# A change to a kernel

A Trainium2 kernel in Tile for eight cores. Each change is traced through the code before it is run; then its result is given, and at the end why.

## The reference

~~~python
import numpy as np
import jax
import jax.numpy as jnp
def _softmax(x, axis=-1):
    return jax.nn.softmax(x, axis=axis)
def _gelu(x):
    return jax.nn.gelu(x, approximate=True)
def _silu(x):
    return jax.nn.silu(x)
def _sigmoid(x):
    return jax.nn.sigmoid(x)
def _layernorm(x, axis=-1, eps=1e-05):
    m = jnp.mean(x, axis=axis, keepdims=True)
    v = jnp.var(x, axis=axis, keepdims=True)
    return (x - m) / jnp.sqrt(v + eps)
def _scatter_add(tgt, idx, src, axis=0):
    return tgt.at[idx].add(src)
def _segment_sum(src, seg, n):
    return jax.ops.segment_sum(src, seg, n)
kernel_name = 'mk_seq_preln_d1_jaxref_r8_adc419'
def setup_float32(seed: int=0):
    np.random.seed(seed)
    _w = jnp.asarray
    def _L0_attn_setup():
        import jax, jax.numpy as jnp
        import numpy as np
        key = jax.random.key(0)
        B, L, d_model, d_state, expand = (2, 256, 128, 16, 2)
        d_inner = expand * d_model
        ks = jax.random.split(key, 8)
        s = lambda k, shape, scale: jax.random.normal(k, shape, dtype=jnp.float32) * scale
        x = s(ks[0], (B, L, d_model), 1.0)
        W_in = s(ks[1], (d_model, 2 * d_inner), 0.02)
        W_delta = s(ks[2], (d_inner, d_inner), 0.02)
        b_delta = s(ks[3], (d_inner,), 0.02)
        W_B = s(ks[4], (d_inner, d_state), 0.02)
        W_C = s(ks[5], (d_inner, d_state), 0.02)
        A_log = jnp.log(jnp.broadcast_to(jnp.arange(1, d_state + 1, dtype=jnp.float32), (d_inner, d_state)))
        D_param = jnp.ones((d_inner,), dtype=jnp.float32)
        W_out = s(ks[6], (d_inner, d_model), 0.02)
        return dict(x=x, W_in=W_in, W_delta=W_delta, b_delta=b_delta, W_B=W_B, W_C=W_C, A_log=A_log, D_param=D_param, W_out=W_out)
    _L0_attn_in = _L0_attn_setup()
    def _L0_ffn_setup():
        import jax, jax.numpy as jnp
        import numpy as np
        E, K = (8, 4)
        B, S, D = (4, 128, 128)
        H = D * 2 * 4 // 3
        def _swiglu(u, w1, w2, w3):
            h = jnp.einsum('...d,hd->...h', u, w1)
            v = jnp.einsum('...d,hd->...h', u, w2)
            return jnp.einsum('...h,dh->...d', jax.nn.sigmoid(h) * h * v, w3)
        key = jax.random.key(0)
        ks = jax.random.split(key, 9)
        std = 0.02
        return {'x': jax.random.normal(ks[0], (B, S, D), jnp.float32), 'Wg': jax.random.normal(ks[1], (E, D), jnp.float32) * std, 'routing_bias': jnp.zeros((E,), jnp.float32), 'W1': jax.random.normal(ks[2], (E, H, D), jnp.float32) * std, 'W2': jax.random.normal(ks[3], (E, H, D), jnp.float32) * std, 'W3': jax.random.normal(ks[4], (E, D, H), jnp.float32) * std, 'Ws1': jax.random.normal(ks[5], (H, D), jnp.float32) * std, 'Ws2': jax.random.normal(ks[6], (H, D), jnp.float32) * std, 'Ws3': jax.random.normal(ks[7], (D, H), jnp.float32) * std}
    _L0_ffn_in = _L0_ffn_setup()
    _d = {'L0_attn_x': _L0_attn_in['x'], 'L0_attn_W_in': _L0_attn_in['W_in'], 'L0_attn_W_delta': _L0_attn_in['W_delta'], 'L0_attn_b_delta': _L0_attn_in['b_delta'], 'L0_attn_W_B': _L0_attn_in['W_B'], 'L0_attn_W_C': _L0_attn_in['W_C'], 'L0_attn_A_log': _L0_attn_in['A_log'], 'L0_attn_D_param': _L0_attn_in['D_param'], 'L0_attn_W_out': _L0_attn_in['W_out'], 'L0_ffn_Wg': _L0_ffn_in['Wg'], 'L0_ffn_routing_bias': _L0_ffn_in['routing_bias'], 'L0_ffn_W1': _L0_ffn_in['W1'], 'L0_ffn_W2': _L0_ffn_in['W2'], 'L0_ffn_W3': _L0_ffn_in['W3'], 'L0_ffn_Ws1': _L0_ffn_in['Ws1'], 'L0_ffn_Ws2': _L0_ffn_in['Ws2'], 'L0_ffn_Ws3': _L0_ffn_in['Ws3']}
    _x0 = _d['L0_attn_x']
    _d['L0_attn_x'] = jax.random.normal(jax.random.fold_in(jax.random.key(0), 1), (32, 256, 128), dtype=_x0.dtype)
    del _x0
    return _d
def reference_float32(L0_attn_x, L0_attn_W_in, L0_attn_W_delta, L0_attn_b_delta, L0_attn_W_B, L0_attn_W_C, L0_attn_A_log, L0_attn_D_param, L0_attn_W_out, L0_ffn_Wg, L0_ffn_routing_bias, L0_ffn_W1, L0_ffn_W2, L0_ffn_W3, L0_ffn_Ws1, L0_ffn_Ws2, L0_ffn_Ws3):
    def _L0_attn_ref(x, W_in, W_delta, b_delta, W_B, W_C, A_log, D_param, W_out):
        import jax, jax.numpy as jnp
        import numpy as np
        d_inner = W_delta.shape[0]
        x_and_res = x @ W_in
        u, res = (x_and_res[..., :d_inner], x_and_res[..., d_inner:])
        u = jax.nn.silu(u)
        delta = jax.nn.softplus(u @ W_delta + b_delta)
        Bm = u @ W_B
        Cm = u @ W_C
        A = -jnp.exp(A_log)
        def step(h, inp):
            d_t, B_t, C_t, u_t = inp
            dA = jnp.exp(d_t[..., None] * A)
            h = dA * h + d_t[..., None] * B_t[:, None, :] * u_t[..., None]
            y_t = jnp.einsum('bdn,bn->bd', h, C_t)
            return (h, y_t)
        Bsz = x.shape[0]
        h0 = jnp.zeros((Bsz, d_inner, A.shape[1]), dtype=x.dtype)
        xs = (jnp.swapaxes(delta, 0, 1), jnp.swapaxes(Bm, 0, 1), jnp.swapaxes(Cm, 0, 1), jnp.swapaxes(u, 0, 1))
        _, ys = jax.lax.scan(step, h0, xs)
        y = jnp.swapaxes(ys, 0, 1) + u * D_param
        y = y * jax.nn.silu(res)
        return y @ W_out
    def _L0_ffn_ref(x, Wg, routing_bias, W1, W2, W3, Ws1, Ws2, Ws3):
        import jax, jax.numpy as jnp
        import numpy as np
        E, K = (8, 4)
        B, S, D = (4, 128, 128)
        H = D * 2 * 4 // 3
        def _swiglu(u, w1, w2, w3):
            h = jnp.einsum('...d,hd->...h', u, w1)
            v = jnp.einsum('...d,hd->...h', u, w2)
            return jnp.einsum('...h,dh->...d', jax.nn.sigmoid(h) * h * v, w3)
        gate = jnp.einsum('bsd,ed->bse', x, Wg) + routing_bias
        _, top_idx = jax.lax.top_k(gate, K)
        mask = jax.nn.one_hot(top_idx, E, dtype=gate.dtype).sum(-2)
        masked_gate = jnp.where(mask > 0, gate, -jnp.inf)
        probs = jax.nn.softmax(masked_gate, axis=-1)
        weights = probs * mask
        out = _swiglu(x, Ws1, Ws2, Ws3)
        h1 = jnp.einsum('bsd,ehd->ebsh', x, W1)
        h2 = jnp.einsum('bsd,ehd->ebsh', x, W2)
        eo = jnp.einsum('ebsh,edh->ebsd', jax.nn.sigmoid(h1) * h1 * h2, W3)
        out = out + jnp.einsum('ebsd,bse->bsd', eo, weights)
        return out
    x = L0_attn_x
    x = x + _L0_attn_ref(_layernorm(x, axis=-1), L0_attn_W_in, L0_attn_W_delta, L0_attn_b_delta, L0_attn_W_B, L0_attn_W_C, L0_attn_A_log, L0_attn_D_param, L0_attn_W_out)
    x = x + _L0_ffn_ref(_layernorm(x, axis=-1), L0_ffn_Wg, L0_ffn_routing_bias, L0_ffn_W1, L0_ffn_W2, L0_ffn_W3, L0_ffn_Ws1, L0_ffn_Ws2, L0_ffn_Ws3)
    return x
_drawn_inputs = setup_float32
def setup_float32(seed=0):
    import zlib
    import numpy as np
    out = dict(_drawn_inputs(seed))
    spreads = {'L0_attn_D_param': (1.0, 0.6), 'L0_ffn_routing_bias': (0.0, 2.0)}
    factors = {'L0_attn_W_in': 8.0,
     'L0_attn_W_delta': 8.0,
     'L0_attn_b_delta': 8.0,
     'L0_attn_W_B': 8.0,
     'L0_attn_W_C': 8.0,
     'L0_attn_A_log': 8.0,
     'L0_attn_W_out': 8.0,
     'L0_ffn_Wg': 37.81,
     'L0_ffn_W1': 35.015,
     'L0_ffn_W2': 31.429,
     'L0_ffn_W3': 31.298,
     'L0_ffn_Ws1': 39.49,
     'L0_ffn_Ws2': 38.112,
     'L0_ffn_Ws3': 35.633}
    for name, (base, spread) in spreads.items():
        noise = np.random.default_rng([zlib.crc32(name.encode()), seed]).standard_normal(out[name].shape)
        drawn = base * np.exp(spread * noise) if base else spread * noise
        out[name] = jnp.asarray(drawn.astype(out[name].dtype))
    for name, factor in factors.items():
        out[name] = (out[name] * factor).astype(out[name].dtype)
    return out
def setup_inputs():
    return {k: jnp.asarray(v).astype(jnp.bfloat16) for k, v in setup_float32(0).items()}
def reference(**inputs):
    out = reference_float32(**{k: v.astype(jnp.float32) for k, v in inputs.items()})
    return jax.tree.map(lambda v: v.astype(jnp.bfloat16), out)
~~~

## The kernel

This version passes the check below.

~~~python
from contextlib import ExitStack
from concourse import mybir
import concourse.bass as bass
from concourse.masks import make_identity
A = mybir.AluOpType
F = mybir.ActivationFunctionType
BF = mybir.dt.bfloat16
F32 = mybir.dt.float32
FR = mybir.dt.float32r
T = 256
W = 512
N = 16
H = 341
E = 8
HN = (128, 128, 85)
AXES = ("core_a", "core_b", "hbm")
def input_shard_spec():
    s = (AXES, None, None)
    return {"L0_attn_x": s, "L0_ffn_W1": s, "L0_ffn_W2": s, "L0_ffn_W3": s}
def kernel(tc, ins, outs):
    nc = tc.nc
    V, S, P, G, Q = nc.vector, nc.scalar, nc.tensor, nc.gpsimd, nc.sync
    out = outs[0][:, :, :]
    ins = {k: v[tuple(slice(None) for _ in v.shape)] for k, v in ins.items()}
    x = ins["L0_attn_x"]
    with ExitStack() as st:
        en = st.enter_context
        cst = en(tc.sbuf_pool(name="const", bufs=1))
        w1 = en(tc.sbuf_pool(name="w1", bufs=1))
        w2 = en(tc.sbuf_pool(name="w2", bufs=2))
        w3 = en(tc.sbuf_pool(name="w3", bufs=3))
        w4 = en(tc.sbuf_pool(name="w4", bufs=4))
        w6 = en(tc.sbuf_pool(name="w6", bufs=6))
        dr = en(tc.tile_pool(name="dr", bufs=1, space=bass.MemoryType.DRAM))
        pd = en(tc.psum_pool(name="pd", bufs=2))
        py = en(tc.psum_pool(name="py", bufs=1))
        ph = en(tc.psum_pool(name="ph", bufs=3))
        po = en(tc.psum_pool(name="po", bufs=1))
        en(tc.manual_schedule(engines={mybir.EngineType.Activation, mybir.EngineType.PE, mybir.EngineType.DVE, mybir.EngineType.Pool}))
        wall = cst.tile([128, 8, 9 * 128], BF, name="wall")
        every = [dr.tile([128, 8, 512], BF, name=f"every{p}") for p in range(2)]
        cc = en(tc.collective(replica_groups=[list(range(8))], shared_outs=[wall[:], every[0][:, :, :], every[1][:, :, :]], sems=3))
        x_sb = cst.tile([128, 4, 2, 128], BF, name="x_sb")
        winb = cst.tile([128, 512], BF, name="winb")
        alog = cst.tile([128, 2, N], BF, name="alog")
        wdel = cst.tile([128, 2, 256], FR, name="wdel")
        wb = cst.tile([128, 2, N], FR, name="wb")
        wc = cst.tile([128, 2, N], FR, name="wc")
        bdf = cst.tile([128, 2], F32, name="bdf")
        dpf = cst.tile([128, 2], F32, name="dpf")
        wout = cst.tile([128, 2, 128], BF, name="wout")
        wg = cst.tile([8, 128], BF, name="wg")
        rb = cst.tile([128, E], BF, name="rb")
        xv = x.rearrange("b (p c) d -> p b c d", c=2)
        Q.dma_start(out=x_sb[:, 0:2], in_=xv[:, 0:2])
        S.dma_start(out=winb[:], in_=ins["L0_attn_W_in"])
        Q.dma_start(out=alog[:], in_=ins["L0_attn_A_log"].rearrange("(k p) n -> p k n", p=128))
        Q.dma_start(out=x_sb[:, 2:4], in_=xv[:, 2:4])
        ident = cst.tile([128, 128], BF, name="ident")
        make_identity(nc, ident[:])
        G.dma_start(out=wdel[:], in_=ins["L0_attn_W_delta"].rearrange("(k p) n -> p k n", p=128))
        G.dma_start(out=wb[:], in_=ins["L0_attn_W_B"].rearrange("(k p) n -> p k n", p=128))
        G.dma_start(out=wc[:], in_=ins["L0_attn_W_C"].rearrange("(k p) n -> p k n", p=128))
        with nc.allow_non_contiguous_dma(reason="small"):
            G.dma_start(out=bdf[:], in_=ins["L0_attn_b_delta"].rearrange("(k p) -> p k", p=128))
            G.dma_start(out=dpf[:], in_=ins["L0_attn_D_param"].rearrange("(k p) -> p k", p=128))
        raws = []
        for sfx in ("W", "Ws"):
            r1 = cst.tile([128, 3, 128], BF, name="r1" + sfx)
            r2 = cst.tile([128, 3, 128], BF, name="r2" + sfx)
            r3 = cst.tile([128, H], BF, name="r3" + sfx)
            g1, g2, g3 = [ins[f"L0_ffn_W{i}"][0] if sfx == "W" else ins[f"L0_ffn_Ws{i}"] for i in (1, 2, 3)]
            for r, g in ((r1, g1), (r2, g2)):
                Q.dma_start(out=r[:, 0:2, :], in_=g[0:256, :].rearrange("(j p) d -> p j d", p=128))
                Q.dma_start(out=r[0:85, 2, :], in_=g[256:341, :])
            Q.dma_start(out=r3[:], in_=g3)
            raws.append((r1, r2, r3))
        Q.dma_start(out=wout[:], in_=ins["L0_attn_W_out"].rearrange("(k p) n -> p k n", p=128))
        Q.dma_start(out=wg[:], in_=ins["L0_ffn_Wg"])
        Q.dma_start(out=rb[:], in_=ins["L0_ffn_routing_bias"].unsqueeze(0).broadcast_to([128, E]))
        mhalf = cst.tile([128, 8], F32, name="mhalf")
        G.memset(mhalf[:], -0.5)
        identR = cst.tile([128, 128], FR, name="identR")
        V.tensor_copy(identR[:], ident[:])
        win = cst.tile([128, 512], FR, name="win")
        V.tensor_scalar(win[:], winb[:], 0.5, None, A.mult)
        af = cst.tile([128, 2, N], F32, name="af")
        S.activation(af[:], alog[:], F.Exp)
        V.tensor_scalar(af[:], af[:], -1.0, None, A.mult)
        ND = 12
        dAs = [cst.tile([128, 2, T], F32, name=f"dA{i}") for i in range(ND)]
        for t in dAs:
            G.memset(t[:, :, 0:1], 0.0)
        def layernorm(xin, dst, tg):
            sts = w2.tile([128, 4, 6], F32, tag="st" + tg, name="sts")
            mv = w2.tile([128, 4, 2], F32, tag="mv" + tg, name="mv")
            for c in range(4):
                V.bn_stats(sts[:, c, :], xin[:, c, :])
            for c in range(4):
                V.bn_aggr(mv[:, c, :], sts[:, c, :])
            rs = w2.tile([128, 4], F32, tag="rs" + tg, name="rs")
            G.tensor_scalar(rs[:], mv[:, :, 1], 1e-5, None, A.add)
            G.tensor_tensor(rs[:], rs[:], mhalf[:, 0:4], A.pow)
            yield
            yield
            for c in range(4):
                V.tensor_scalar(dst[:, c, :], xin[:, c, :], mv[:, c, 0:1], rs[:, c:c + 1], A.subtract, A.mult)
        uT = [cst.tile([128, 2, W], FR, name=f"uT{p}") for p in range(2)]
        rT = [cst.tile([128, 2, W], BF, name=f"rT{p}") for p in range(2)]
        xnT = [cst.tile([128, W], FR, name=f"xnT{p}") for p in range(2)]
        def hbank(dt=F32, n=512):
            return ph.tile([128, n], dt, tag="h", name="hb")
        def norm1(p):
            xn = w1.tile([128, 4, 128], FR, name="xn")
            yield from layernorm(x_sb[:, 2 * p:2 * p + 2].rearrange("p b c d -> p (b c) d"), xn, "a")
            pt = hbank(FR)
            for c in range(4):
                P.transpose(pt[:, c * 128:(c + 1) * 128], xn[:, c, :], identR[:])
            yield
            V.tensor_copy(xnT[p][:].rearrange("d (b p c) -> d b c p", b=2, c=2), pt[:].rearrange("d (b c p) -> d b c p", b=2, c=2))
            yield
        def inproj(p, col, k):
            pu = hbank()
            P.matmul(pu[:], lhsT=win[:, col + k * 128:col + (k + 1) * 128], rhs=xnT[p][:], start=True, stop=True)
            return pu
        def gated_tanh(p, dst, col):
            for k in range(2):
                pu = inproj(p, col, k)
                th = w2.tile([128, W], F32, name="th")
                S.activation(th[:], pu[:], F.Tanh)
                yield
                V.scalar_tensor_tensor(dst[p][:, k, :], th[:], 1.0, pu[:], A.add, A.mult)
                yield
        dl = [None, None]
        duT = [None, None]
        btok = [None, None]
        du = [None, None]
        cdr = dr.tile([2, N, W], F32, name="cdr")
        def delta_act(p):
            dl[p] = w1.tile([128, 2, W], F32, tag=f"dl{p}", name="dl")
            for m in range(2):
                pdl = hbank()
                for k in range(2):
                    P.matmul(pdl[:], lhsT=wdel[:, k, m * 128:(m + 1) * 128], rhs=uT[p][:, k, :], start=k == 0, stop=k == 1)
                S.activation(dl[p][:, m, :], pdl[:], F.Softplus, bias=bdf[:, m:m + 1])
        def delta_fin(p):
            du = w1.tile([128, 2, W], FR, name="du")
            duT[p] = w1.tile([128, 4, 256], FR, tag=f"duT{p}", name="duT")
            for m in range(2):
                V.tensor_tensor(du[:, m, :], dl[p][:, m, :], uT[p][:, m, :], A.mult)
                if p:
                    yield
                pt = hbank(FR)
                for c in range(4):
                    P.transpose(pt[:, c * 128:(c + 1) * 128], du[:, m, c * 128:(c + 1) * 128], identR[:])
                if p:
                    yield
                V.tensor_copy(duT[p][:, :, m * 128:(m + 1) * 128], pt[:].rearrange("p (c d) -> p c d", c=4))
                yield
        def bproj(p):
            btok[p] = w1.tile([128, 4, N], F32, tag=f"btok{p}", name="btok")
            pbc = hbank()
            for c in range(4):
                for k in range(2):
                    P.matmul(pbc[:, c * N:(c + 1) * N], lhsT=uT[p][:, k, c * 128:(c + 1) * 128], rhs=wb[:, k, :], start=k == 0, stop=k == 1)
            yield
            V.tensor_copy(btok[p][:], pbc[:, 0:4 * N].rearrange("p (c n) -> p c n", c=4))
        def cproj(p):
            pcc = hbank()
            for k in range(2):
                P.matmul(pcc[0:N, :], lhsT=wc[:, k, :], rhs=uT[p][:, k, :], start=k == 0, stop=k == 1)
            yield
            ctmp = w1.tile([N, W], F32, name="ctmp")
            V.tensor_copy(ctmp[:], pcc[0:N, :])
            Q.dma_start(out=cdr[p], in_=ctmp[:])
        Ds = {}
        Cs = {}
        def makeD(p, q):
            D = w2.tile([128, 4, 4, 128], FR, name="D")
            Ds[p, q] = D
            for c in range(4):
                G.affine_select(out=D[:, c], in_=btok[p][:, c, q * 4:(q + 1) * 4].unsqueeze(2).broadcast_to([128, 4, 128]),
                                compare_op=A.is_equal, fill=0.0, base=0, pattern=[[0, 4], [-1, 128]], channel_multiplier=1)
                yield
        def loadC(p, i):
            C = w6.tile([128, 2, W], F32, name="C")
            Q.dma_start(out=C[:], in_=cdr[p, i * 2:(i + 1) * 2].unsqueeze(0).broadcast_to([128, 2, W]))
            Cs[p, i] = C
        def directC(p, i):
            C = w6.tile([128, 2, W], F32, name="C")
            for n in range(2):
                pc = hbank()
                for k in range(2):
                    P.matmul(pc[:], lhsT=wc[:, k, 2 * i + n:2 * i + n + 1].broadcast_to([128, 128]), rhs=uT[p][:, k, :], start=k == 0, stop=k == 1)
                V.tensor_copy(C[:, n, :], pc[:])
            Cs[p, i] = C
        x1 = [cst.tile([128, 4, 128], F32, name=f"x1{p}") for p in range(2)]
        xn2T = [cst.tile([128, W], BF, name=f"xn2T{p}") for p in range(2)]
        xws = [None, None]
        dAt = {}
        ecnt = [0]
        def exps(p, i):
            dA = dAs[ecnt[0] % ND]
            ecnt[0] += 1
            n, m = i // 2, i % 2
            S.activation(dA[:, :, 1:T], dl[p][:, m, :].rearrange("p (b t) -> p b t", b=2)[:, :, 1:T], F.Exp, scale=af[:, m, n:n + 1])
            dAt[p, i] = dA
        pbs = {}
        def dbu(p, i):
            n, m = i // 2, i % 2
            pb = pd.tile([128, W], F32, name="pb")
            for c in range(4):
                P.matmul(pb[:, c * 128:(c + 1) * 128], lhsT=duT[p][:, c, m * 128:(m + 1) * 128], rhs=Ds[p, n // 4][:, c, n % 4, :], start=True, stop=True)
            pbs[p, i] = pb
        yps = {}
        prs = {}
        def scan(p, i):
            n, m = i // 2, i % 2
            hs = w4.tile([128, W], F32, name="hs")
            pr = w6.tile([128, W], FR, name="pr")
            V.tensor_tensor_scan(hs[:], dAt[p, i][:].rearrange("p b t -> p (b t)"), pbs[p, i][:], 0.0, A.mult, A.add)
            G.tensor_tensor(pr[:], hs[:], Cs[p, n // 2][:, n % 2, :], A.mult)
            prs[p, i] = pr
        def ysum(p, i):
            n, m = i // 2, i % 2
            if n == 0:
                yps[p, m] = py.tile([128, W], F32, tag=f"y{m}", name="yp")
                P.matmul(yps[p, m][:], lhsT=diagd[:, m, :], rhs=uT[p][:, m, :], start=True, stop=False)
            P.matmul(yps[p, m][:], lhsT=identR[:], rhs=prs[p, i][:], start=False, stop=n == N - 1)
        def ssm_loop(p, tasks, ahead, on_step=None):
            YL = 3
            e = max([i for (q, i) in dAt if q == p], default=-1) + 1
            dbu(p, 0)
            for i in range(32):
                while e < min(32, i + ahead(i)):
                    exps(p, e)
                    e += 1
                if i % 8 == 0 and i // 8 + 1 < 4:
                    dgen = makeD(p, i // 8 + 1)
                if i % 2 == 0 and i // 2 + 4 < N // 2 and (p, i // 2 + 4) not in Cs:
                    loadC(p, i // 2 + 4)
                if i + 1 < 32:
                    dbu(p, i + 1)
                if on_step is not None:
                    on_step(i)
                scan(p, i)
                next(dgen, None)
                if i >= YL:
                    ysum(p, i - YL)
                tasks(i)
            for i in range(32 - YL, 32):
                ysum(p, i)
        def post(p):
            yg = w1.tile([128, 2, W], BF, name="yg")
            for m in range(2):
                V.tensor_tensor(yg[:, m, :], yps[p, m][:], rT[p][:, m, :], A.mult)
            yield
            pa = hbank()
            for b in range(2):
                for c in range(2):
                    for m in range(2):
                        P.matmul(pa[:, (2 * b + c) * 128:(2 * b + c + 1) * 128], lhsT=yg[:, m, b * T:(b + 1) * T].rearrange("d (p c) -> d c p", c=2)[:, c, :], rhs=wout[:, m, :], start=m == 0, stop=m == 1)
            yield
            V.tensor_tensor(x1[p][:], pa[:].rearrange("p (c d) -> p c d", c=4), x_sb[:, 2 * p:2 * p + 2].rearrange("p b c d -> p (b c) d"), A.add)
            xn2 = w1.tile([128, 4, 128], BF, name="xn2")
            yield from layernorm(x1[p], xn2, "b")
            yield
            pt = hbank(BF, 1024)
            for c in range(4):
                P.transpose(pt[:, c * 128:(c + 1) * 128], xn2[:, c, :], ident[:])
            yield
            V.tensor_copy(xn2T[p][:], pt[:, 0:W])
            yield
        wts = [None, None]
        def router(p):
            pg = hbank()
            for c in range(4):
                P.matmul(pg[:, c * E:(c + 1) * E], lhsT=xn2T[p][:, c * 128:(c + 1) * 128], rhs=wgT[:], start=True, stop=True)
            yield
            gate = w2.tile([128, 4, E], F32, name="gate")
            V.tensor_tensor(gate[:], pg[:, 0:4 * E].rearrange("p (c e) -> p c e", c=4), rb[:].unsqueeze(1).broadcast_to([128, 4, E]), A.add)
            top = w2.tile([128, 4, 8], F32, name="top")
            mk = w2.tile([128, 4, E], F32, name="mk")
            ex = w2.tile([128, 4, E], F32, name="ex")
            sm = w2.tile([128, 4], F32, name="sm")
            wt = w2.tile([128, 4, E], BF, name="wt")
            for c in range(4):
                V.max(top[:, c, :], gate[:, c, :])
            V.tensor_tensor(ex[:], gate[:], top[:, :, 0:1].broadcast_to([128, 4, E]), A.subtract)
            S.activation(ex[:], ex[:], F.Exp)
            V.tensor_tensor(mk[:], gate[:], top[:, :, 3:4].broadcast_to([128, 4, E]), A.is_ge)
            yield
            V.tensor_tensor(ex[:], ex[:], mk[:], A.mult)
            V.tensor_reduce(sm[:], ex[:], mybir.AxisListType.X, A.add)
            V.reciprocal(sm[:], sm[:])
            V.tensor_tensor(wt[:], ex[:], sm[:].unsqueeze(2).broadcast_to([128, 4, E]), A.mult)
            wts[p] = wt
            xws[p] = w1.tile([128, E, W], BF, tag=f"xw{p}", name="xw")
            yield
        def xw_pe(p, e):
            pw = hbank()
            for c in range(4):
                P.matmul(pw[:, c * 128:(c + 1) * 128], lhsT=wts[p][:, c, e:e + 1].broadcast_to([128, 128]), rhs=ident[:], start=True, stop=True)
            return pw
        def xw_dve(p, e, pw):
            V.tensor_tensor(xws[p][:, e, :], pw[:], xn2T[p][:], A.mult)
        ops = [None, None]
        UN = [(e, j) for e in (8, 0, 1, 2, 3, 4, 5, 6, 7) for j in range(3)]
        h12 = {}
        gts = {}
        def wview(e):
            return (wall[:, e, :] if e < E else shT[:]).rearrange("p (k h) -> p k h", h=128)
        def f_h(p, u, alt=False):
            e, j = UN[u]
            M = HN[j]
            wv = wview(e)
            p1 = pd.tile([128, W], F32, name="pb") if alt else hbank()
            P.matmul(p1[0:M, :], lhsT=wv[:, j, 0:M], rhs=xn2T[p][:], start=True, stop=True)
            p2 = hbank()
            P.matmul(p2[0:M, :], lhsT=wv[:, 3 + j, 0:M], rhs=(xws[p][:, e, :] if e < E else xn2T[p][:]), start=True, stop=True)
            h12[p, u] = (p1, p2)
        sgs = {}
        def f_act(p, u):
            M = HN[UN[u][1]]
            sg = w6.tile([128, W], BF, name="sg")
            S.activation(sg[0:M, :], h12[p, u][0][0:M, :], F.Silu)
            sgs[p, u] = sg
        def f_mul(p, u):
            M = HN[UN[u][1]]
            gt = w6.tile([128, W], BF, name="gt")
            V.tensor_tensor(gt[0:M, :], sgs[p, u][0:M, :], h12[p, u][1][0:M, :], A.mult)
            gts[p, u] = gt
        def f_out(p, u):
            e, j = UN[u]
            M = HN[j]
            if u == 0:
                ops[p] = po.tile([128, 512], F32, name="op")
            for c in range(4):
                P.matmul(ops[p][:, c * 128:(c + 1) * 128], lhsT=gts[p, u][0:M, c * 128:(c + 1) * 128], rhs=wview(e)[0:M, 6 + j, :],
                         start=u == 0 and c == 0, stop=u == len(UN) - 1 and c == 3, skip_group_check=True)
        def finish(p):
            y = w1.tile([128, 4, 128], BF, tag=f"yo{p}", name="y")
            V.tensor_tensor(y[:], ops[p][:].rearrange("p (c d) -> p c d", c=4), x1[p][:], A.add)
            inc = cc.remote_dma_broadcast_einops(every[p][:, :, :], y[:].rearrange("p c d -> p (c d)"), remote_sem=cc.sems[1 + p], repeat="R p f -> S p R f")
            cc.wait_inc(cc.sems[1 + p], inc, acquire=[every[p][:, :, :]])
            for b in range(2):
                Q.dma_start(out=out.rearrange("(r b) (p c) d -> b p r (c d)", r=8, c=2)[2 * p + b], in_=every[p][:, :, b * 256:(b + 1) * 256])
        mine = cst.tile([128, 9 * 128], BF, name="mine")
        shT = cst.tile([128, 9 * 128], BF, name="shT")
        def prep(dst, rr):
            r1, r2, r3 = rr
            G.memset(dst[64:128, 8 * 128:], 0.0)
            G.memset(dst[:, 341:384], 0.0)
            G.memset(dst[:, 384 + 341:768], 0.0)
            for i, r in enumerate((r1, r2)):
                pt = hbank(BF, 1024)
                for j in range(3):
                    P.transpose(pt[:, j * 128:j * 128 + HN[j]], r[0:HN[j], j, :], ident[0:HN[j], 0:HN[j]])
                yield
                V.tensor_copy(dst[:, i * 384:i * 384 + H], pt[:, 0:H])
                yield
            pt = hbank(BF, 1024)
            for j in range(3):
                P.transpose(pt[0:HN[j], j * 128:(j + 1) * 128], r3[:, j * 128:j * 128 + HN[j]], ident[:])
            yield
            V.tensor_copy(dst[:, 768:1024], pt[:, 0:256])
            V.tensor_copy(dst[0:85, 1024:1152], pt[0:85, 256:384])
            yield
        def send_weights():
            inc = cc.remote_dma_broadcast_einops(wall[:], mine[:], remote_sem=cc.sems[0], repeat="R p f -> S p R f")
            cc.wait_inc(cc.sems[0], inc, acquire=[wall[:]])
            yield
        def run(g):
            for _ in g:
                pass
        def chain(*gs):
            for g in gs:
                yield from g
        run(norm1(0))
        run(gated_tanh(0, uT, 0))
        delta_act(0)
        run(bproj(0))
        run(makeD(0, 0))
        run(delta_fin(0))
        directC(0, 0)
        run(cproj(0))
        for i in range(1, 4):
            loadC(0, i)
        diagd = cst.tile([128, 2, 128], FR, name="diagd")
        for k in range(2):
            V.tensor_scalar(diagd[:, k, :], ident[:], dpf[:, k:k + 1], None, A.mult)
        wgT = cst.tile([128, E], BF, name="wgT")
        def gateT():
            pt = hbank(BF, 1024)
            P.transpose(pt[:, 0:E], wg[:], ident[0:8, 0:8])
            yield
            V.tensor_copy(wgT[:], pt[:, 0:E])
            yield
        def phase1_silu():
            for dst, col in ((uT, 0), (rT, 256)):
                for k in range(2):
                    pu = inproj(1, col, k)
                    S.activation(dst[1][:, k, :], pu[:], F.Silu, scale=2.0)
            delta_act(1)
            yield
        def more0():
            yield from gated_tanh(0, rT, 256)
            yield from norm1(1)
            yield from prep(mine, raws[0])
            yield from send_weights()
            yield from bproj(1)
            yield from cproj(1)
            yield
            for i in range(4):
                loadC(1, i)
            yield from delta_fin(1)
            yield from makeD(1, 0)
            yield from gateT()
            yield from prep(shT, raws[1])
        BURST0 = 9
        g0 = more0()
        def tasks0(i):
            if i == BURST0:
                run(phase1_silu())
            next(g0, None)
        ssm_loop(0, tasks0, lambda i: 12 if i <= BURST0 else 8)
        run(g0)
        def more1():
            yield from post(0)
            yield from router(0)
            for e in range(E):
                pw = xw_pe(0, e)
                yield
                xw_dve(0, e, pw)
        g1 = more1()
        fu = [0]
        B1 = {20: 27}
        def tasks1(i):
            next(g1, None)
        ssm_loop(1, tasks1, lambda i: 12)
        run(g1)
        def ffn_run(p, alt, lazy):
            n = len(UN)
            for s in range(n + 3):
                if s < n:
                    f_h(p, s, alt)
                    f_act(p, s)
                if 1 <= s <= n:
                    f_mul(p, s - 1)
                if lazy and s % 3 == 0 and s // 3 < E:
                    xw_dve(p, s // 3, xw_pe(p, s // 3))
                if 2 <= s < n + 2:
                    f_out(p, s - 2)
        ffn_run(0, False, False)
        finish(0)
        run(post(1))
        run(router(1))
        ffn_run(1, True, True)
        finish(1)
~~~

## The check

Each version is built for the chip and then run in the instruction-level simulator with its race detector on. The run must end, and the outputs must be finite and agree with the reference within bounds. A version can fail by a data race, a semaphore race, a deadlock, NaN or inf, wrong values, a read of memory that it has not written, or a refusal by the build. The simulator fills memory that was never written with NaN and refuses most reads of bytes that still belong to an earlier tile. Tile gives a tile its slot at its first write; tiles of one tag take their slots in the order in which the code first writes them, while other ready work may be reordered; a deadlock over slots is found when the kernel is built.

## Change 1, to the kernel above

~~~diff
--- before.py
+++ after.py
@@ -38,8 +38,8 @@
         po = en(tc.psum_pool(name="po", bufs=1))
         en(tc.manual_schedule(engines={mybir.EngineType.Activation, mybir.EngineType.PE, mybir.EngineType.DVE, mybir.EngineType.Pool}))
         wall = cst.tile([128, 8, 9 * 128], BF, name="wall")
-        every = [dr.tile([128, 8, 512], BF, name=f"every{p}") for p in range(2)]
-        cc = en(tc.collective(replica_groups=[list(range(8))], shared_outs=[wall[:], every[0][:, :, :], every[1][:, :, :]], sems=3))
+        every = [dr.tile([8, 128, 256], BF, name=f"every{b}") for b in range(4)]
+        cc = en(tc.collective(replica_groups=[list(range(8))], shared_outs=[wall[:]] + [t[:, :, :] for t in every], sems=5))
         x_sb = cst.tile([128, 4, 2, 128], BF, name="x_sb")
         winb = cst.tile([128, 512], BF, name="winb")
         alog = cst.tile([128, 2, N], BF, name="alog")
@@ -60,10 +60,11 @@
         make_identity(nc, ident[:])
         G.dma_start(out=wdel[:], in_=ins["L0_attn_W_delta"].rearrange("(k p) n -> p k n", p=128))
         G.dma_start(out=wb[:], in_=ins["L0_attn_W_B"].rearrange("(k p) n -> p k n", p=128))
-        G.dma_start(out=wc[:], in_=ins["L0_attn_W_C"].rearrange("(k p) n -> p k n", p=128))
-        with nc.allow_non_contiguous_dma(reason="small"):
-            G.dma_start(out=bdf[:], in_=ins["L0_attn_b_delta"].rearrange("(k p) -> p k", p=128))
-            G.dma_start(out=dpf[:], in_=ins["L0_attn_D_param"].rearrange("(k p) -> p k", p=128))
+        def late_loads():
+            with nc.allow_non_contiguous_dma(reason="small"):
+                G.dma_start(out=bdf[:], in_=ins["L0_attn_b_delta"].rearrange("(k p) -> p k", p=128))
+                G.dma_start(out=wc[:], in_=ins["L0_attn_W_C"].rearrange("(k p) n -> p k n", p=128))
+                G.dma_start(out=dpf[:], in_=ins["L0_attn_D_param"].rearrange("(k p) -> p k", p=128))
         raws = []
         for sfx in ("W", "Ws"):
             r1 = cst.tile([128, 3, 128], BF, name="r1" + sfx)
@@ -79,7 +80,7 @@
         Q.dma_start(out=wg[:], in_=ins["L0_ffn_Wg"])
         Q.dma_start(out=rb[:], in_=ins["L0_ffn_routing_bias"].unsqueeze(0).broadcast_to([128, E]))
         mhalf = cst.tile([128, 8], F32, name="mhalf")
-        G.memset(mhalf[:], -0.5)
+        V.memset(mhalf[:], -0.5)
         identR = cst.tile([128, 128], FR, name="identR")
         V.tensor_copy(identR[:], ident[:])
         win = cst.tile([128, 512], FR, name="win")
@@ -90,7 +91,7 @@
         ND = 12
         dAs = [cst.tile([128, 2, T], F32, name=f"dA{i}") for i in range(ND)]
         for t in dAs:
-            G.memset(t[:, :, 0:1], 0.0)
+            V.memset(t[:, :, 0:1], 0.0)
         def layernorm(xin, dst, tg):
             sts = w2.tile([128, 4, 6], F32, tag="st" + tg, name="sts")
             mv = w2.tile([128, 4, 2], F32, tag="mv" + tg, name="mv")
@@ -136,9 +137,11 @@
         btok = [None, None]
         du = [None, None]
         cdr = dr.tile([2, N, W], F32, name="cdr")
-        def delta_act(p):
+        def delta_act(p, gb=None):
             dl[p] = w1.tile([128, 2, W], F32, tag=f"dl{p}", name="dl")
             for m in range(2):
+                if m == 1 and gb is not None:
+                    next(gb)
                 pdl = hbank()
                 for k in range(2):
                     P.matmul(pdl[:], lhsT=wdel[:, k, m * 128:(m + 1) * 128], rhs=uT[p][:, k, :], start=k == 0, stop=k == 1)
@@ -175,13 +178,17 @@
             Q.dma_start(out=cdr[p], in_=ctmp[:])
         Ds = {}
         Cs = {}
-        def makeD(p, q):
+        def makeD(p, q, parts=1):
             D = w2.tile([128, 4, 4, 128], FR, name="D")
-            Ds[p, q] = D
-            for c in range(4):
-                G.affine_select(out=D[:, c], in_=btok[p][:, c, q * 4:(q + 1) * 4].unsqueeze(2).broadcast_to([128, 4, 128]),
-                                compare_op=A.is_equal, fill=0.0, base=0, pattern=[[0, 4], [-1, 128]], channel_multiplier=1)
-                yield
+            for n in range(4):
+                Ds[p, q * 4 + n] = D
+            k = 4 // parts
+            for h in range(parts):
+                for c in range(4):
+                    n0 = q * 4 + h * k
+                    G.affine_select(out=D[:, c, h * k:(h + 1) * k, :], in_=btok[p][:, c, n0:n0 + k].unsqueeze(2).broadcast_to([128, k, 128]),
+                                    compare_op=A.is_equal, fill=0.0, base=0, pattern=[[0, k], [-1, 128]], channel_multiplier=1)
+                    yield
         def loadC(p, i):
             C = w6.tile([128, 2, W], F32, name="C")
             Q.dma_start(out=C[:], in_=cdr[p, i * 2:(i + 1) * 2].unsqueeze(0).broadcast_to([128, 2, W]))
@@ -192,7 +199,7 @@
                 pc = hbank()
                 for k in range(2):
                     P.matmul(pc[:], lhsT=wc[:, k, 2 * i + n:2 * i + n + 1].broadcast_to([128, 128]), rhs=uT[p][:, k, :], start=k == 0, stop=k == 1)
-                V.tensor_copy(C[:, n, :], pc[:])
+                S.activation(C[:, n, :], pc[:], F.Copy)
             Cs[p, i] = C
         x1 = [cst.tile([128, 4, 128], F32, name=f"x1{p}") for p in range(2)]
         xn2T = [cst.tile([128, W], BF, name=f"xn2T{p}") for p in range(2)]
@@ -210,14 +217,14 @@
             n, m = i // 2, i % 2
             pb = pd.tile([128, W], F32, name="pb")
             for c in range(4):
-                P.matmul(pb[:, c * 128:(c + 1) * 128], lhsT=duT[p][:, c, m * 128:(m + 1) * 128], rhs=Ds[p, n // 4][:, c, n % 4, :], start=True, stop=True)
+                P.matmul(pb[:, c * 128:(c + 1) * 128], lhsT=duT[p][:, c, m * 128:(m + 1) * 128], rhs=Ds[p, n][:, c, n % 4, :], start=True, stop=True)
             pbs[p, i] = pb
         yps = {}
         prs = {}
         def scan(p, i):
             n, m = i // 2, i % 2
             hs = w4.tile([128, W], F32, name="hs")
-            pr = w6.tile([128, W], FR, name="pr")
+            pr = w4.tile([128, W], FR, name="pr")
             V.tensor_tensor_scan(hs[:], dAt[p, i][:].rearrange("p b t -> p (b t)"), pbs[p, i][:], 0.0, A.mult, A.add)
             G.tensor_tensor(pr[:], hs[:], Cs[p, n // 2][:, n % 2, :], A.mult)
             prs[p, i] = pr
@@ -227,24 +234,26 @@
                 yps[p, m] = py.tile([128, W], F32, tag=f"y{m}", name="yp")
                 P.matmul(yps[p, m][:], lhsT=diagd[:, m, :], rhs=uT[p][:, m, :], start=True, stop=False)
             P.matmul(yps[p, m][:], lhsT=identR[:], rhs=prs[p, i][:], start=False, stop=n == N - 1)
-        def ssm_loop(p, tasks, ahead, on_step=None):
+        def ssm_loop(p, tasks, ahead, predbu=0, dgen=None):
             YL = 3
             e = max([i for (q, i) in dAt if q == p], default=-1) + 1
-            dbu(p, 0)
+            pend = [dgen] if dgen is not None else []
+            if not predbu:
+                dbu(p, 0)
             for i in range(32):
                 while e < min(32, i + ahead(i)):
                     exps(p, e)
                     e += 1
                 if i % 8 == 0 and i // 8 + 1 < 4:
-                    dgen = makeD(p, i // 8 + 1)
+                    pend.append(makeD(p, i // 8 + 1))
                 if i % 2 == 0 and i // 2 + 4 < N // 2 and (p, i // 2 + 4) not in Cs:
                     loadC(p, i // 2 + 4)
-                if i + 1 < 32:
+                if i + 1 < 32 and i + 1 >= predbu:
                     dbu(p, i + 1)
-                if on_step is not None:
-                    on_step(i)
                 scan(p, i)
-                next(dgen, None)
+                for g in pend[:1]:
+                    if next(g, 1) == 1:
+                        pend.pop(0)
                 if i >= YL:
                     ysum(p, i - YL)
                 tasks(i)
@@ -324,11 +333,13 @@
             M = HN[UN[u][1]]
             sg = w6.tile([128, W], BF, name="sg")
             S.activation(sg[0:M, :], h12[p, u][0][0:M, :], F.Silu)
-            sgs[p, u] = sg
+            h2 = w4.tile([128, W], BF, name="h2")
+            S.activation(h2[0:M, :], h12[p, u][1][0:M, :], F.Copy)
+            sgs[p, u] = (sg, h2)
         def f_mul(p, u):
             M = HN[UN[u][1]]
-            gt = w6.tile([128, W], BF, name="gt")
-            V.tensor_tensor(gt[0:M, :], sgs[p, u][0:M, :], h12[p, u][1][0:M, :], A.mult)
+            gt = w4.tile([128, W], BF, name="gt")
+            V.tensor_tensor(gt[0:M, :], sgs[p, u][0][0:M, :], sgs[p, u][1][0:M, :], A.mult)
             gts[p, u] = gt
         def f_out(p, u):
             e, j = UN[u]
@@ -338,13 +349,13 @@
             for c in range(4):
                 P.matmul(ops[p][:, c * 128:(c + 1) * 128], lhsT=gts[p, u][0:M, c * 128:(c + 1) * 128], rhs=wview(e)[0:M, 6 + j, :],
                          start=u == 0 and c == 0, stop=u == len(UN) - 1 and c == 3, skip_group_check=True)
-        def finish(p):
-            y = w1.tile([128, 4, 128], BF, tag=f"yo{p}", name="y")
-            V.tensor_tensor(y[:], ops[p][:].rearrange("p (c d) -> p c d", c=4), x1[p][:], A.add)
-            inc = cc.remote_dma_broadcast_einops(every[p][:, :, :], y[:].rearrange("p c d -> p (c d)"), remote_sem=cc.sems[1 + p], repeat="R p f -> S p R f")
-            cc.wait_inc(cc.sems[1 + p], inc, acquire=[every[p][:, :, :]])
-            for b in range(2):
-                Q.dma_start(out=out.rearrange("(r b) (p c) d -> b p r (c d)", r=8, c=2)[2 * p + b], in_=every[p][:, :, b * 256:(b + 1) * 256])
+        def finish(p, b, op):
+            bb = 2 * p + b
+            y = w1.tile([128, 2, 128], BF, tag=f"yo{bb}", name="y")
+            V.tensor_tensor(y[:], op.rearrange("p (c d) -> p c d", c=2), x1[p][:, 2 * b:2 * b + 2, :], A.add)
+            inc = cc.remote_dma_broadcast_einops(every[bb][:, :, :], y[:].rearrange("p c d -> p (c d)"), remote_sem=cc.sems[1 + bb], repeat="R p f -> S R p f")
+            cc.wait_inc(cc.sems[1 + bb], inc, acquire=[every[bb][:, :, :]])
+            Q.dma_start(out=out.rearrange("(r b) (p c) d -> b r p (c d)", r=8, c=2)[bb], in_=every[bb][:, :, :])
         mine = cst.tile([128, 9 * 128], BF, name="mine")
         shT = cst.tile([128, 9 * 128], BF, name="shT")
         def prep(dst, rr):
@@ -376,17 +387,76 @@
         def chain(*gs):
             for g in gs:
                 yield from g
-        run(norm1(0))
+        GR = []
+        for a, b in ((8, 0), (1, 2), (3, 4), (5, 6)):
+            GR += [((a, 0), (a, 1)), ((b, 0), (b, 1)), ((a, 2), (b, 2))]
+        GR += [((7, 0), (7, 1)), ((7, 2),)]
+        def ffn_last(lazy):
+            items = [(b, g) for b in range(2) for g in range(len(GR))]
+            st_ = {}
+            opsb = {}
+            done_e = -1
+            for s_ in range(len(items) + 2):
+                if s_ < len(items):
+                    b, g = items[s_]
+                    gr = GR[g]
+                    M = HN[gr[0][1]]
+                    wd = len(gr) * T
+                    p1 = pd.tile([128, W], F32, name="pb")
+                    p2 = hbank()
+                    bs = slice(b * T, (b + 1) * T)
+                    for i, (e, j) in enumerate(gr):
+                        P.matmul(p1[0:M, i * T:(i + 1) * T], lhsT=wview(e)[:, j, 0:M], rhs=xn2T[1][:, bs], start=True, stop=True)
+                    for i, (e, j) in enumerate(gr):
+                        if e < E and e > done_e:
+                            done_e = e
+                            xw_dve(1, e, xw_pe(1, e))
+                    for i, (e, j) in enumerate(gr):
+                        P.matmul(p2[0:M, i * T:(i + 1) * T], lhsT=wview(e)[:, 3 + j, 0:M], rhs=(xws[1][:, e, bs] if e < E else xn2T[1][:, bs]), start=True, stop=True)
+                    sg = w6.tile([128, W], BF, name="sg")
+                    S.activation(sg[0:M, 0:wd], p1[0:M, 0:wd], F.Silu)
+                    h2 = None
+                    if s_ % 2:
+                        h2 = w4.tile([128, W], BF, name="h2")
+                        S.activation(h2[0:M, 0:wd], p2[0:M, 0:wd], F.Copy)
+                    st_[s_] = (M, wd, sg, h2 if h2 is not None else p2)
+                if 1 <= s_ <= len(items):
+                    M, wd, sg, h2 = st_[s_ - 1]
+                    gt = w4.tile([128, W], BF, name="gt")
+                    V.tensor_tensor(gt[0:M, 0:wd], sg[0:M, 0:wd], h2[0:M, 0:wd], A.mult)
+                    st_[s_ - 1] = gt
+                if s_ >= 2:
+                    b, g = items[s_ - 2]
+                    gt = st_[s_ - 2]
+                    if g == 0:
+                        opsb[b] = po.tile([128, 512], F32, name="op") if b == 0 else py.tile([128, W], F32, tag="y0", name="yp")
+                    for i, (e, j) in enumerate(GR[g]):
+                        M = HN[j]
+                        for c in range(2):
+                            P.matmul(opsb[b][:, c * 128:(c + 1) * 128], lhsT=gt[0:M, i * T + c * 128:i * T + (c + 1) * 128], rhs=wview(e)[0:M, 6 + j, :],
+                                     start=g == 0 and i == 0 and c == 0, stop=g == len(GR) - 1 and i == len(GR[g]) - 1 and c == 1, skip_group_check=True)
+                    if g == len(GR) - 1:
+                        finish(1, b, opsb[b][:, 0:256])
+        gen = norm1(0)
+        next(gen)
+        late_loads()
+        run(gen)
         run(gated_tanh(0, uT, 0))
-        delta_act(0)
-        run(bproj(0))
-        run(makeD(0, 0))
-        run(delta_fin(0))
+        gb = bproj(0)
+        delta_act(0, gb)
+        gd = delta_fin(0)
+        next(gd)
+        next(gb, None)
+        gD = makeD(0, 0, 2)
+        for _ in range(4):
+            next(gD)
+        diagd = cst.tile([128, 2, 128], FR, name="diagd")
+        dbu(0, 0)
+        run(gd)
+        for i in range(3):
+            exps(0, i)
+        dbu(0, 1)
         directC(0, 0)
-        run(cproj(0))
-        for i in range(1, 4):
-            loadC(0, i)
-        diagd = cst.tile([128, 2, 128], FR, name="diagd")
         for k in range(2):
             V.tensor_scalar(diagd[:, k, :], ident[:], dpf[:, k:k + 1], None, A.mult)
         wgT = cst.tile([128, E], BF, name="wgT")
@@ -404,6 +474,9 @@
             delta_act(1)
             yield
         def more0():
+            yield from cproj(0)
+            for i in range(1, 5):
+                loadC(0, i)
             yield from gated_tanh(0, rT, 256)
             yield from norm1(1)
             yield from prep(mine, raws[0])
@@ -417,43 +490,53 @@
             yield from makeD(1, 0)
             yield from gateT()
             yield from prep(shT, raws[1])
-        BURST0 = 9
+        BURST0 = 13
         g0 = more0()
         def tasks0(i):
             if i == BURST0:
                 run(phase1_silu())
             next(g0, None)
-        ssm_loop(0, tasks0, lambda i: 12 if i <= BURST0 else 8)
+        ssm_loop(0, tasks0, lambda i: 12 if i <= BURST0 else 8, predbu=2, dgen=gD)
         run(g0)
         def more1():
             yield from post(0)
             yield from router(0)
+            prev = None
             for e in range(E):
                 pw = xw_pe(0, e)
-                yield
-                xw_dve(0, e, pw)
+                if prev is not None:
+                    xw_dve(0, *prev)
+                prev = (e, pw)
+                if e % 2:
+                    yield
+            xw_dve(0, *prev)
+            yield
         g1 = more1()
-        fu = [0]
-        B1 = {20: 27}
+        fu = [0, 0]
+        def ffn0_step(k):
+            new = range(fu[0], min(fu[0] + k, len(UN)))
+            for u in new:
+                f_h(0, u)
+                f_act(0, u)
+            old = range(fu[1], fu[0])
+            for u in old:
+                f_out(0, u)
+            for u in new:
+                f_mul(0, u)
+            fu[1], fu[0] = fu[0], fu[0] + len(new)
+        BURSTS = {s0 + d for s0 in (15, 21, 27) for d in range(4)}
         def tasks1(i):
             next(g1, None)
-        ssm_loop(1, tasks1, lambda i: 12)
+            if i in BURSTS:
+                ffn0_step(2)
+        ssm_loop(1, tasks1, lambda i: 12 if i not in BURSTS else 0)
         run(g1)
-        def ffn_run(p, alt, lazy):
-            n = len(UN)
-            for s in range(n + 3):
-                if s < n:
-                    f_h(p, s, alt)
-                    f_act(p, s)
-                if 1 <= s <= n:
-                    f_mul(p, s - 1)
-                if lazy and s % 3 == 0 and s // 3 < E:
-                    xw_dve(p, s // 3, xw_pe(p, s // 3))
-                if 2 <= s < n + 2:
-                    f_out(p, s - 2)
-        ffn_run(0, False, False)
-        finish(0)
-        run(post(1))
+        gp = post(1)
+        while fu[1] < len(UN):
+            ffn0_step(2)
+            next(gp, None)
+        run(gp)
+        for b in range(2):
+            finish(0, b, ops[0][:, b * 256:(b + 1) * 256])
         run(router(1))
-        ffn_run(1, True, True)
-        finish(1)
+        ffn_last(True)
~~~

### Trace

1. Hunks in order.
 - `every`: four `[8,128,256]` DRAM tiles, `sems=5`.
 - `late_loads`: the bdf, wc and dpf loads move later on the Pool queue.
 - The memsets of mhalf and of the dA column 0 go to Vector.
 - `delta_act(p, gb)` steps bproj between its halves.
 - `makeD(p, q, parts)`: Ds is keyed by n; with parts=2, eight yields instead of four.
 - `directC` evacuates by ScalarE Copy.
 - `dbu` reads `Ds[p, n]`; `pr` goes from w6 to w4.
 - `ssm_loop`: predbu, a `pend` list of D generators, one `next` per trip.
 - `f_act`/`f_mul`: p2 is copied to `h2` (w4), gt moves to w4.
 - `finish(p, b, op)` works per batch half; `ffn_last` and GR are new.
 - The prologue is reordered; `cproj(0)` and `loadC(0,1..3)` move into `more0`, which also issues `loadC(0,4)`; BURST0 is 13.
 - `more1`, `ffn0_step`, BURSTS and the tail are rewritten.

2. Late loads. `next(gen)` runs norm1 up to the first yield in layernorm, then `late_loads()` issues. First readers: `delta_act(0)` for bdf, `directC(0,0)` for wc, the `diagd` tensor_scalar for dpf. All come after `late_loads()` in the code, so each has a writer before it.

3. Prologue PSUM. Tag h has three slots. delta_act(0) takes pdl0, pbc, pdl1. `next(gd)` takes a fourth, the slot of pdl0, which the first Softplus frees; that Softplus needs only pdl0. Vector then copies duT m=0 and btok. PE order pdl0, pbc, pdl1, transposes needs nothing later on PE. No cycle.

4. First half of D. `gD = makeD(0, 0, 2)` gives k=2. The four `next(gD)` calls write `D[:, c, 0:2, :]` for c=0..3. Each output is [128,2,128], the pattern is `[[0, 2], [-1, 128]]`, the input is broadcast to [128,2,128]: the shapes agree, and GpSimd touches SBUF only. `dbu(0,0)` and `dbu(0,1)` have n=0 and read `D[:, c, 0, :]`: written. duT m=1 is filled by `run(gd)` before `dbu(0,1)`.

5. Second half of D: is it complete when n=2 first reads it? A trip's order is exps, append, loadC, `dbu(p, i + 1)`, `scan(p, i)`, then one `next` on `pend[:1]`. The list starts as [gD].
 - i=0: no dbu (1 < predbu). After scan, `D[:,0,2:4]` is written.
 - i=1: dbu(0,2), n=1, reads index 1, written. Then `D[:,1,2:4]`.
 - i=2: dbu(0,3), n=1, written. Then `D[:,2,2:4]`.
 - i=3: dbu(0,4), n=2, reads `Ds[p, n][:, c, n % 4, :]` = `D[:, c, 2, :]` for c=0..3. `D[:,3,2:4]` is written only by the `next` after this.
 So the c=3 matmul of dbu(0,4) reads bytes that nothing has written. Dependencies follow code order, so the later affine_select is placed behind this read, not before it. D is the first tile of its tag in a bufs=2 pool, so its slot holds no earlier data.

6. The next D makes a second instance. At i=4, gD is exhausted: `next(g, 1) == 1` pops it and does no work. makeD(0,1), appended at i=0, starts at i=5 with c=0, then c=1 at i=6. At i=7, dbu(0,8) has n=4 and reads all four c; c=2 comes after it at i=7 and c=3 at i=8. Two more blocks are unwritten. makeD(0,2) runs at i=10..13, before dbu(0,16) at i=15: that one is in time. makeD(0,3) runs at i=16..19, before dbu(0,24) at i=23.

7. C loads. Before the loop Cs holds only (0,0). At i=0 the condition `i // 2 + 4 < N // 2 and (p, i // 2 + 4) not in Cs` is true for 4, so `loadC(0, 4)` issues a DMA from `cdr[0, 8:10]`. Who wrote it? `Q.dma_start(out=cdr[p], in_=ctmp[:])` in cproj(0), which now runs inside g0: the first `next(g0)` at the end of trip 0 issues the matmuls, the second at trip 1 issues the copy and the DMA. So the trip-0 load reads a DRAM tile before any write. `more0` loads (0,4) again at trip 1 and replaces `Cs[0,4]`; the scan therefore uses good data for n=8 and 9, but the first read still happened. Six slots serve C0, the stray C4, C1, C2, C3 and C4, and the stray needs no later reader: no slot cycle there.

8. exps slots. ND=12; at trip i the highest e is i+11, whose slot is that of scan i-1, already issued. In loop 1 with ahead 0 at 15..18, e stays 26; trip 19 goes up to 30, slot of 18, scanned. Safe.

9. FFN in loop 1. more1 yields seven times in post (trips 0..6), three in router (7..9), five in the xw loop (10..14). It ends before burst 15, so xws is ready for u=3. In `ffn0_step`, each p1 and p2 is freed by ScalarE Silu and Copy, so three h slots circulate. `gt` in w4 has at most two old and two new. `pr` in w4 with YL=3 holds four, and `ysum(i-3)` comes after scan(i), so scan(i+1) finds a slot whose reader is issued.

10. ffn_last. On even steps p2 stays in PSUM until the next step's mult. Then p2 old, one pw and p2 new make three h slots; a group brings at most one new expert. The Vector order is xw_dve, then mult, which frees p2 old. `tensor_tensor` has one PSUM input at most. Accumulator y0 is released by the yg reads in post(1). `finish` for four halves uses `sems[1 + bb]`, 1..4 of five. The inside of the collective is not printed.

11. Weighing. Two places read unwritten memory on every schedule: the trip-0 load of `cdr[0,8:10]`, and the c=3 block of D in dbu(0,4), whose values go on into the scan. No slot cycle or illegal operand was found ahead of them. The simulator fills such bytes with NaN, so the symptom may be seen as NaN; the fault itself is the unwritten read. Forecast: failure by a read of memory never written.

Verdict before the run: it reads memory that it has not written, or goes out of bounds (chance of passing: 3 in 100).

### Result

The version produced NaN or inf.

~~~text
concourse.bass_interp.WorkerFailure: Worker process crashed during simulation: 1 (exit code 1), 2 (exit code 1), 3 (exit code 1), 4 (exit code 1), 5 (exit code 1), 6 (exit code 1), 7 (exit code 1), 8 (exit code 1)
Worker 1 raised bass_rust.NonfiniteError: cdr_216 has 131072 nan elements, 100%
(The other workers' errors are in this exception's `raised`, and on stderr.)
~~~

## Trying a fix

Step 7 found it: trip 0's `loadC(0, 4)` reads `cdr` unwritten. Its broadcast source counts 128 * 2 * 512 = 131072 elements, the message's number, 100% NaN. `loadC(0, 4)` must follow `cproj(0)`. The late blocks of D from steps 5 and 6 are the same slip.

~~~diff
--- before.py
+++ after.py
@@ -247,12 +247,11 @@
                 if i % 8 == 0 and i // 8 + 1 < 4:
                     pend.append(makeD(p, i // 8 + 1))
-                if i % 2 == 0 and i // 2 + 4 < N // 2 and (p, i // 2 + 4) not in Cs:
+                if (p or i) and i % 2 == 0 and i // 2 + 4 < N // 2 and (p, i // 2 + 4) not in Cs:
                     loadC(p, i // 2 + 4)
+                while pend and next(pend[0], 1) == 1:
+                    pend.pop(0)
                 if i + 1 < 32 and i + 1 >= predbu:
                     dbu(p, i + 1)
                 scan(p, i)
-                for g in pend[:1]:
-                    if next(g, 1) == 1:
-                        pend.pop(0)
                 if i >= YL:
                     ysum(p, i - YL)
~~~

Trip 0 of loop 0 loads nothing; `more0` loads C1 to C4 at trip 1 and loop 1 keeps `loadC(1, 4)`. gD fills its second half at trips 0 to 3, `makeD(0, 1)` runs at trips 4 to 7, each before its `dbu`. D(0,2) starts at trip 8, after slot reader dbu(0,7). The new Pool order makes no cycle. What remains open is the unprinted collective and the extra bf16 rounding of `h2`. Chance of passing: 82 in 100.

The patched version passed the check.

The run confirms that the patched lines build, end and agree with the reference; nothing ran on a chip. It cures the fault: no load reads `cdr` before `cproj(0)` writes it. The new place of `next` was not run without the new condition on `loadC`, so it is not proven alone. It puts a trip's `affine_select` ahead of its `dbu` and `scan`. Running `cproj(0)` before the loop would also order the load.

## Why change 1 failed

A read that meets unwritten memory can stop the run; the check and the message give that rule. Dependencies follow code order, so a write that stands later in the code cannot serve an earlier read. Before the change `run(cproj(0))` stood ahead of the loop and protected the first prefetch.

On a chip the reported `cdr` load would bring in bytes that nobody uses: for it only the checker objects. The late `D` blocks do reach the scan.

The trace in hindsight. The forecast was right that the version fails by a read of unwritten `cdr`; the message reports it as NaN. Step 7 decided it.

One step is false. Step 11: "Two places read unwritten memory". By step 6 `dbu(0,8)` also reads the c=2 and c=3 blocks of the second `D`, so there are four blocks: one of `cdr`, three of `D`.

The second fault, of step 5 and step 6, is absent from the patched version: the first `D` is complete at trip 3 and the second at trip 7, each ahead of that trip's `dbu`. The failing run settles the `cdr` read; no run showed the `D` reads. Step 10 left the collective's inside open, as it is not printed.

To carry over. When a write moves into a generator that a loop steps, find the trip at which each part of it is issued and compare it with every read in the loop, prefetches whose key is not yet in the dictionary among them.
